# A change to a kernel

A Trainium2 kernel in raw Bass for eight cores. Each change is traced through the code before it is run; then its result is given, and at the end why.

## The inputs

From the reference program:

~~~python
kernel_name = 'mk_sandwich_d2_jaxref_1024_09c590'
~~~

The reference program's inputs, by name, type and shape, before any split over the cores:

~~~text
L0_attn_x: float32 [8, 2048, 1024]
L0_attn_q_heads: float32 [1024, 1024]
L0_attn_k_heads: float32 [1024, 1024]
L0_attn_v_heads: float32 [1024, 1024]
L0_attn_output_proj: float32 [1024, 1024]
L0_ffn_ln1_w: float32 [1024]
L0_ffn_ln2_w: float32 [1024]
L0_ffn_wqkv: float32 [1536, 1024]
L0_ffn_wo: float32 [1024, 1024]
L0_ffn_gate_w: float32 [8, 1024]
L0_ffn_w13: float32 [8, 4096, 1024]
L0_ffn_w2: float32 [8, 1024, 2048]
L1_attn_time_mix_k: float32 [1024]
L1_attn_time_mix_v: float32 [1024]
L1_attn_time_mix_r: float32 [1024]
L1_attn_W_k: float32 [1024, 1024]
L1_attn_W_v: float32 [1024, 1024]
L1_attn_W_r: float32 [1024, 1024]
L1_attn_W_o: float32 [1024, 1024]
L1_attn_time_decay: float32 [1024]
L1_attn_time_first: float32 [1024]
L1_ffn_gate_W: float32 [8, 1024]
L1_ffn_gate_b: float32 [8]
L1_ffn_wi_W: float32 [4096, 1024]
L1_ffn_wi_b: float32 [4096]
L1_ffn_wo_W: float32 [1024, 4096]
L1_ffn_wo_b: float32 [1024]
L1_ffn_lora_A: float32 [8, 4, 1024]
L1_ffn_lora_B: float32 [8, 4096, 4]
~~~

## The kernel

This version passes the check below. Parts that the changes do not touch are left out, as marked.

~~~python
import contextlib
import numpy as np
import concourse.bass as bass
import concourse.mybir as mybir
from concourse.bass_utils import run_bass_kernel_spmd
F32 = mybir.dt.float32
BF16 = mybir.dt.bfloat16
AF = mybir.ActivationFunctionType
ALU = mybir.AluOpType
AX = mybir.AxisListType
D = 1024
T = 2048
NDT = 8
CH = 512
NCH = T // CH
# ... lines 16 to 20 left out
NEXP = 8
FD4 = 4096
LN_EPS = 1e-5
NB = 23
NS = 4
SLABW = 12288
BT = 256
# ... lines 28 to 30 left out
        self.h, self.base, self.step, self.pool = h, base, step, pool
# ... lines 32 to 36 left out
        self.nc, self.es = nc, es
        self.spare, self.spare_g = [], []
        self.made = 0
        first = (nc.sbuf_base + 31) // 32 * 32
        self.room = [(first, nc.sbuf_usable_end)]
    def take(self, name, step, pool):
        if pool:
            h, base = pool.pop()
            return Sig(h, base, step, pool)
        self.made += 1
        return Sig(self.es.enter_context(self.nc.semaphore(f"{name}_{self.made}")), 0, step, pool)
    def sig(self, name, step=1):
        return self.take(name, step, self.spare)
    def gsig(self, name):
        return self.take(name, 16, self.spare_g)
    def end(self, sig, n):
        sig.pool.insert(0, (sig.h, sig.base + n * sig.step))
    def sb(self, es, name, shape, dt, high=False):
        size = 1
        for n in shape[1:]:
            size *= n
        size = (size * mybir.dt.size(dt) + 31) // 32 * 32
        gaps = [g for g in self.room if g[1] - g[0] >= size]
        if not gaps: raise MemoryError(f"{name} {size} {self.room}")
        a, b = gaps[-1] if high else gaps[0]
        at = (b - size) // 32 * 32 if high else a
        self.room.remove((a, b))
        self.room = sorted(self.room + [g for g in ((a, at), (at + size, b)) if g[1] > g[0]])
        es.callback(self.give_back, at, at + size)
        return self.nc.alloc_sbuf_tensor_at(name, shape, dt, offset=at)
# ... lines 67 to 72 left out
    def ps(self, es, name, shape, dt=F32):
        return es.enter_context(self.nc.psum_tensor(name, shape, dt))
def stage_consts(K, es, es_c):
    nc = K.nc
    K.identb = K.sb(es, "C_identb", [128, 128], BF16)
    K.eps = K.sb(es, "C_eps", [128, 1], F32)
    K.trimask = K.sb(es_c, "C_trimask", [128, 128], BF16)
    K.swapb = K.sb(es_c, "C_swapb", [128, 128], BF16)
# ... lines 81 to 88 left out
        def _(y):
            for tile, h in ((tri, tri_h), (ident, ident_h), (swap, swap_h)):
                y.dma_start(out=tile[:], in_=h).then_inc(c_ld.h, 16)
        @blk.gpsimd
        def _(g):
            g.wait_ge(*c_ld(3))
            g.tensor_copy(out=K.trimask[:], in_=tri[:])
            g.tensor_copy(out=K.identb[:], in_=ident[:])
            g.tensor_copy(out=K.swapb[:], in_=swap[:])
        @blk.vector
        def _(v):
            v.memset(K.eps[:], LN_EPS)
# ... lines 101 to 128 left out
def stage_attention(K, tag, U, wq, wk, vp, attn_o, loads, wo, copies, swap=None):
    nc = K.nc
    LAG, NE, NR = 2, 8, 3
# ... lines 132 to 139 left out
    NU = len(units)
# ... lines 141 to 159 left out
        E = [K.sb(es, f"{tag}_E{i}", [128, 2 * CH], BF16) for i in range(NE)]
# ... lines 161 to 246 left out
            def _(s_):
                for s in range(NSTEP):
                    col0 = step_of(s)[3]
                    s_.wait_ge(*sc_done(s + 1))
                    if s >= NE:
                        s_.wait_ge(*av_done(s - NE + 1))
                    s_.activation(out=both(E[s % NE], col0, CH - col0), in_=both(pss[s % 2], col0, CH - col0),
                                  func=AF.Exp, scale=0.125).then_inc(ex_done.h, 1)
# ... lines 255 to 391 left out
        self.w, self.w_ld, self.vp, self.n = w, w_ld, vp, heads * HD
        self.pv = [K.ps(es, f"{tag}_pv{i}", [128, self.n]) for i in range(2)]
        self.mm, self.out = K.sig("v_mm"), K.sig("v_out")
# ... lines 395 to 399 left out
    def project(self, t, U, i, u_ready):
        if i == 0:
            t.wait_ge(*self.w_ld(1))
        if i >= 2:
            t.wait_ge(*self.out(i - 1))
        t.wait_ge(*u_ready(i + 1))
        for h in range(0, self.n, 512):
            n = min(512, self.n)
            for dt in range(NDT):
                mm = t.matmul(self.pv[i % 2][:, h:h + n], U[:, dt * T + i * 128:dt * T + (i + 1) * 128],
                              self.w[:, dt * self.n + h:dt * self.n + h + n], start=(dt == 0), stop=(dt == NDT - 1))
        mm.then_inc(self.mm.h, 1)
# ... lines 412 to 415 left out
def stage_ln_head(K, tag, xin, dst, values, fetch):
    nc = K.nc
    NX = 4
    with contextlib.ExitStack() as es:
        xr = [K.sb(es, f"{tag}_x{i}", [128, D], F32) for i in range(NX)]
        hb = [K.sb(es, f"{tag}_h{i}", [128, D], BF16) for i in range(2)]
        ptr = [K.ps(es, f"{tag}_ptr{i}", [128, D], BF16) for i in range(2)]
        P = Pipe(K, es, tag)
# ... lines 424 to 426 left out
        V = Values(K, es, tag, values[0], wv_ld, values[2], HEADS)
        with nc.Block() as blk:
            @blk.gpsimd
            def _(g):
                g.dma_start(out=values[0][:], in_=values[1]).then_inc(wv_ld.h, 16)
                for tile, source, sig in fetch:
                    g.dma_start(out=tile[:], in_=source).then_inc(sig.h, 16)
                V.ones(g)
            @blk.sync
            def _(y):
                for i in range(NTT):
                    if i >= NX:
                        y.wait_ge(*u_done(i - NX + 1))
                    y.dma_start(out=xr[i % NX][:], in_=xin[i * 128:(i + 1) * 128, :]).then_inc(x_ld[i % NX].h, 16)
            @blk.vector
            def _(v):
                for k in range(NTT + 6):
                    if 1 <= k <= NTT:
                        P.shift(v, k - 1)
                    if k < NTT:
                        v.wait_ge(*x_ld[k % NX](k // NX + 1))
                        P.stats(v, k, xr[k % NX])
                    i = k - 6
                    if i >= 0:
                        v.wait_ge(*V.mm(i + 1))
                        out, src = V.place(i)
                        v.tensor_copy(out=out, in_=src).then_inc(V.out.h, 1)
# ... lines 454 to 471 left out
            def _(t):
                for i in range(NTT + 2):
                    if i < NTT:
                        t.wait_ge(*u_done(i + 1))
                        if i >= 2:
                            t.wait_ge(*out_done(i - 1))
                        turn_tile(t, K, ptr[i % 2], hb[i % 2], tr_done)
                    if i >= 2:
                        V.project(t, dst, i - 2, out_done)
# ... lines 481 to 487 left out
def stage_join(K, tag, xin, xnew, dst, src=None, weight=None, base=None, moe=None, u_rows=None, rms_w=None, values=None,
               fetch=(), copies=None):
    nc = K.nc
    NX = 4
    with contextlib.ExitStack() as es:
        xr = [K.sb(es, f"{tag}_x{i}", [128, D], F32) for i in range(NX)]
        hb = [K.sb(es, f"{tag}_h{i}", [128, D], BF16) for i in range(2)]
        ptr = [K.ps(es, f"{tag}_ptr{i}", [128, D], BF16) for i in range(2)]
        P, Q = Pipe(K, es, tag + "p"), Pipe(K, es, tag + "q")
# ... lines 497 to 517 left out
        if values is not None:
            V = Values(K, es, tag, *values)
# ... lines 520 to 525 left out
                def _(g):
                    for tile, source, sig in fetch:
                        g.dma_start(out=tile[:], in_=source).then_inc(sig.h, 16)
                    if values is not None:
                        for out, source in copies[0]:
                            g.dma_start(out=out, in_=source).then_inc(copies[1].h, 16)
                        V.ones(g)
            if moe is not None:
                @blk.gpsimd
                def _(g):
                    for i in range(NTT):
                        for c in range(2):
                            if i >= 3:
                                g.wait_ge(*y_add(2 * (i - 3) + c + 1))
                            g.indirect_dma_start(out=yg[c][i % 3][:], out_offset=None, in_=ys,
                                                 in_offset=bass.IndirectOffsetOnAxis(
                                                     ap=slots[:, c * NTT + i:c * NTT + i + 1], axis=0)
                                                 ).then_inc(yg_ld[c][i % 3].h, 16)
# ... lines 544 to 709 left out
def stage_wo_rms(K, tag, src, w, R, rms_w, gw_h, hrow, L, copies):
    nc = K.nc
    with contextlib.ExitStack() as es:
        wo, w_ld = w
# ... lines 714 to 722 left out
        py = [K.ps(es, f"{tag}_py{i}", [128, D]) for i in range(2)]
# ... lines 724 to 731 left out
        with nc.Block() as blk:
            @blk.gpsimd
            def _(g):
                g.dma_start(out=gw[:], in_=gw_h).then_inc(gw_ld.h, 16)
                for out, source in copies[0]:
                    g.dma_start(out=out, in_=source).then_inc(copies[1].h, 16)
# ... lines 738 to 757 left out
            def _(t):
                t.wait_ge(*w_ld(1))
                for k in range(NTT + 4):
# ... lines 761 to 777 left out
                    if i >= 0:
# ... lines 779 to 781 left out
                        for dt in range(NDT):
                            mm = t.matmul(psl[:, i * NEXP:(i + 1) * NEXP], hT[i % 2][:, dt * 128:(dt + 1) * 128],
# ... lines 784 to 806 left out
            def _(s):
                for k in range(NTT + 3):
                    if k < NTT:
# ... lines 810 to 815 left out
                        s.activation(out=ms[:, k:k + 1], in_=ms[:, k:k + 1], func=AF.Ln, scale=1.0 / D,
                                     bias=K.eps[:]).then_inc(ms_ln.h, 1)
                        s.wait_ge(*ms_ln(k + 1))
                        s.activation(out=ms[:, k:k + 1], in_=ms[:, k:k + 1], func=AF.Exp,
                                     scale=-0.5).then_inc(rr_done.h, 1)
# ... lines 821 to 850 left out
def stage_route(K, L, pri_h, route_h, w12, slots, w_idx, x_idx, casts):
# ... lines 852 to 854 left out
    with contextlib.ExitStack() as es:
# ... lines 856 to 858 left out
        M = K.sb(es, "B_M", [128, NTT * NEXP], BF16)
# ... lines 860 to 878 left out
        pri_ld, step, ex_done, rk_mm = K.sig("pri_ld", 16), K.sig("step"), K.sig("ex_done"), K.sig("rk_mm")
# ... lines 880 to 887 left out
        def cols(x, n):
# ... lines 889 to 893 left out
        with nc.Block() as blk:
            @blk.sync
            def _(y):
                y.dma_start(out=pri[:], in_=pri_h).then_inc(pri_ld.h, 16)
                y.dma_start(out=rc[:], in_=route_h).then_inc(pri_ld.h, 16)
            @blk.gpsimd
            def _(g):
                g.memset(onesb[:], 1.0).then_inc(cast_done.h, 1)
                g.wait_ge(*pri_ld(2))
                g.tensor_copy(out=trib[:], in_=strict).then_inc(cast_done.h, 1)
                g.wait_ge(*casts(NEXP * NS))
            @blk.tensor
            def _(t):
# ... lines 907 to 913 left out
                for i in range(NTT):
                    mm = t.matmul(psn[:], onesb[:], M[:, i * NEXP:(i + 1) * NEXP], start=(i == 0),
# ... lines 916 to 918 left out
                for q in range(NP):
                    mm = t.matmul(psi[:], oh_lo[:, q * 128:(q + 1) * 128], rhs[:, q * 4 * NB:(q + 1) * 4 * NB],
# ... lines 921 to 923 left out
            def _(s):
                s.wait_ge(*step(14))
                s.activation(out=w2[:], in_=m2[:], func=AF.Exp).then_inc(ex_done.h, 1)
            @blk.vector
            def _(v):
# ... lines 929 to 990 left out
                v.tensor_scalar(out=cols(rhs[:], 4 * NB)[:, :, 0:2 * NB], in0=cols(oh_hi[:], 2 * NB), scalar1=cs[:, 0:1],
                                scalar2=None, op0=ALU.mult).then_inc(oh_done.h, 1)
                v.tensor_tensor(out=cols(rhs[:], 4 * NB)[:, :, 2 * NB:4 * NB], in0=cols(oh_hi[:], 2 * NB),
                                in1=spread(ctt, NP, 2 * NB), op=ALU.mult).then_inc(oh_done.h, 1)
                v.wait_ge(*ex_done(1))
                v.tensor_scalar(out=w12[:, 0:NTT], in0=w2[:], scalar1=1.0, scalar2=None, op0=ALU.add).then_inc(step.h, 1)
# ... lines 997 to 999 left out
                v.tensor_tensor(out=w12[:, NTT:NP], in0=w2[:], in1=w12[:, 0:NTT], op=ALU.mult).then_inc(step.h, 1)
# ... lines 1001 to 1003 left out
                v.scalar_tensor_tensor(out=ids[:], in0=psi[:, 2 * NB:4 * NB], scalar=128.0, in1=ids[:], op0=ALU.mult,
                                       op1=ALU.add).then_inc(step.h, 1)
# ... lines 1006 to 1009 left out
def stage_moe(K, hrow, wbf, w_idx, x_idx, ys):
    nc = K.nc
    NX = 4
    with contextlib.ExitStack() as es:
# ... lines 1014 to 1021 left out
        py = [K.ps(es, f"M_py{i}", [128, D]) for i in range(2)]
        w_ld = [K.gsig(f"w_ld{i}") for i in range(NS)]
# ... lines 1024 to 1029 left out
        with nc.Block() as blk:
            @blk.gpsimd
            def _(g):
                for j in range(NB):
# ... lines 1034 to 1040 left out
                    for s in range(NS):
# ... lines 1042 to 1044 left out
                        g.indirect_dma_start(out=wsl[s][:], out_offset=None, in_=wbf,
                                             in_offset=bass.IndirectOffsetOnAxis(ap=w_idx[:, n:n + 1], axis=0)
                                             ).then_inc(w_ld[s].h, 16)
# ... lines 1048 to 1052 left out
            def down(t, n):
                j, s = n // NS, n % NS
                t.wait_ge(*g_done(2 * n + 2))
                for sub in range(2):
                    if s == 0 and j > 0:
                        t.wait_ge(*y_out[sub](j))
                    for h in range(2):
                        for f in range(4):
                            mm = t.matmul(py[sub][:, h * 512:(h + 1) * 512],
# ... lines 1062 to 1064 left out
                mm.then_inc(sl_done.h, 1)
            @blk.tensor
            def _(t):
                turn(t, 0)
                turn(t, 1)
                for n in range(NSL):
# ... lines 1071 to 1073 left out
                    t.wait_ge(*w_ld[s](j + 1))
                    for fp in range(2):
# ... lines 1076 to 1078 left out
                        for f in range(2):
                            for dt in range(NDT):
                                mm = t.matmul(pg[2 * m % 3][:, f * BT:(f + 1) * BT],
# ... lines 1082 to 1084 left out
                        mm.then_inc(g1_mm.h, 1)
                        if m >= 1:
                            t.wait_ge(*sil_done(m))
                        for f in range(2):
                            for dt in range(NDT):
                                o = 4096 + dt * 512 + (2 * fp + f) * 128
                                mm = t.matmul(pg[(2 * m + 1) % 3][:, f * BT:(f + 1) * BT], wsl[s][:, o:o + 128],
                                              xT[j % 2][:, dt * BT:(dt + 1) * BT], start=(dt == 0),
                                              stop=(dt == NDT - 1))
                        mm.then_inc(g3_mm.h, 1)
# ... lines 1095 to 1100 left out
            def _(s):
                for n in range(NSL + 1):
# ... lines 1103 to 1108 left out
                    if n > 0 and n % NS == 0:
# ... lines 1110 to 1113 left out
                        s.activation(out=yo[0][:], in_=py[0][:], func=AF.Identity).then_inc(y_out[0].h, 1)
            @blk.vector
            def _(v):
# ... lines 1117 to 1125 left out
                for n in range(NSL + 1):
                    j, s = n // NS, n % NS
                    if n < NSL:
                        for m in (2 * n, 2 * n + 1):
# ... lines 1130 to 1133 left out
                            v.tensor_tensor(out=gb[n % 2][:, (m % 2) * 512:(m % 2 + 1) * 512], in0=gs[m % 2][:],
                                            in1=pg[(2 * m + 1) % 3][:], op=ALU.mult).then_inc(g_done.h, 1)
# ... lines 1136 to 1143 left out
            def _(y):
                for q in range(2 * NB):
                    j, sub = q // 2, q % 2
                    y.wait_ge(*y_out[sub](j + 1))
                    y.dma_start(out=ys[q * 128:(q + 1) * 128, :], in_=yo[sub][:]).then_inc(y_st[sub].h, 16)
                for sub in range(2):
                    y.wait_ge(*y_st[sub](NB))
# ... lines 1151 to 1160 left out
def stage_router(K, U, W, pri_h, xam):
    nc = K.nc
    R4 = 32
    NC_ = NEXP + R4
    with contextlib.ExitStack() as es:
# ... lines 1166 to 1174 left out
        gw_ld, c_ld, mm_done, step = K.gsig("gw_ld"), K.sig("c_ld", 16), K.sig("mm"), K.sig("step")
        rep_done, tr_done, out_done = K.sig("rep"), K.sig("tr"), K.sig("out")
        with nc.Block() as blk:
            @blk.gpsimd
            def _(g):
                g.dma_start(out=gw[:], in_=W["gateAT"]).then_inc(gw_ld.h, 16)
            @blk.sync
            def _(y):
                y.dma_start(out=gb[:], in_=W["gate_b"]).then_inc(c_ld.h, 16)
                y.dma_start(out=pri[:], in_=pri_h).then_inc(c_ld.h, 16)
            @blk.tensor
            def _(t):
                t.wait_ge(*gw_ld(1))
                for i in range(NTT):
                    for dt in range(NDT):
# ... lines 1190 to 1192 left out
                        mm = t.matmul(psx[:, i * R4:(i + 1) * R4], u, gw[:, dt * NC_ + NEXP:(dt + 1) * NC_],
                                      start=(dt == 0), stop=(dt == NDT - 1))
                mm.then_inc(mm_done.h, 1)
# ... lines 1196 to 1205 left out
            def _(v):
                v.wait_ge(*c_ld(2))
                v.wait_ge(*mm_done(1))
                v.tensor_tensor(out=L[:], in0=psl[:], in1=gb[:], op=ALU.add).then_inc(step.h, 1)
# ... lines 1210 to 1212 left out
                v.tensor_tensor(out=xa[:].rearrange("p (t e r) -> p t e r", e=NEXP, r=4),
                                in0=psx[:].rearrange("p (t e r) -> p t e r", e=NEXP, r=4), in1=mask,
                                op=ALU.mult).then_inc(step.h, 1)
# ... lines 1216 to 1220 left out
            def _(s):
                for q in range(4):
                    s.wait_ge(*tr_done(q + 1))
                    s.activation(out=xam[:, q * 512:(q + 1) * 512], in_=ptr[q % 2][:],
                                 func=AF.Identity).then_inc(out_done.h, 1)
        for q, n in ((gw_ld, 1), (c_ld, 2), (mm_done, 1), (step, 7), (rep_done, 4), (tr_done, 4), (out_done, 4)):
            K.end(q, n)
def stage_ffn(K, U, xam, W, xin, xout):
# ... lines 1229 to 1231 left out
    with contextlib.ExitStack() as es:
# ... lines 1233 to 1241 left out
        P = Pipe(K, es, "DO")
# ... lines 1243 to 1246 left out
        with nc.Block() as blk:
            @blk.gpsimd
            def _(g):
                g.dma_start(out=bt[:], in_=W["BT4"]).then_inc(bt_ld.h, 16)
                for f in range(4):
                    g.dma_start(out=wi[:, f * 8192:(f + 1) * 8192], in_=W["wiT"][:, f * 8192:(f + 1) * 8192]
                                ).then_inc(wi_ld[f].h, 16)
                for f in range(4):
                    g.dma_start(out=wo[:, f * 8192:(f + 1) * 8192], in_=W["woT2"][:, f * 8192:(f + 1) * 8192]
                                ).then_inc(wo_ld.h, 16)
            @blk.sync
            def _(y):
                y.dma_start(out=wib[:], in_=W["wi_b_pp"]).then_inc(bias_ld.h, 16)
                y.dma_start(out=wob[:], in_=W["wo_b"]).then_inc(bias_ld.h, 16)
                for i in range(NTT):
                    if i > 0:
                        y.wait_ge(*x_st(i))
                    y.dma_start(out=x[:], in_=xin[i * 128:(i + 1) * 128, :]).then_inc(x_ld.h, 16)
                    y.wait_ge(*x_done(i + 1))
                    y.dma_start(out=xout[i * 128:(i + 1) * 128, :], in_=x[:]).then_inc(x_st.h, 16)
                y.wait_ge(*x_st(NTT))
            @blk.tensor
            def _(t):
                t.wait_ge(*bt_ld(1))
                for c in range(NCH):
                    for f in range(NF):
# ... lines 1273 to 1278 left out
                        for dt in range(NDT):
                            t.matmul(psi[n % 4][:], wi[:, o + dt * 1024:o + dt * 1024 + 128],
                                     U[:, dt * T + c * CH:dt * T + (c + 1) * CH], start=(dt == 0), stop=False)
                        q = 32 * (f // 8)
                        t.matmul(psi[n % 4][:], bt[q:q + 32, (f % 8) * 128:(f % 8 + 1) * 128],
                                 xam[q:q + 32, c * CH:(c + 1) * CH], start=False, stop=True,
# ... lines 1285 to 1287 left out
                    for j in range(CT):
# ... lines 1289 to 1291 left out
                        for h in range(2):
                            for f in range(NF):
                                if j == 0 and h == 0:
                                    t.wait_ge(*i_out(c * NF + f + 1))
                                mm = t.matmul(pso[i % 2][:, h * 512:(h + 1) * 512],
                                              inter[:, f * CH + j * 128:f * CH + (j + 1) * 128],
                                              wo[:, f * 1024 + h * 512:f * 1024 + (h + 1) * 512],
                                              start=(f == 0), stop=(f == NF - 1))
                        mm.then_inc(o_mm.h, 1)
            @blk.scalar
            def _(s):
                s.wait_ge(*bias_ld(2))
                for c in range(NCH):
                    for f in range(NF):
                        s.wait_ge(*i_mm(c * NF + f + 1))
                        s.activation(out=inter[:, f * CH:(f + 1) * CH], in_=psi[(c * NF + f) % 4][:], func=AF.Relu,
                                     bias=wib[:, f:f + 1]).then_inc(i_out.h, 1)
                    for j in range(CT):
# ... lines 1310 to 1313 left out
                        s.activation(out=x[:], in_=x[:], func=AF.Identity,
                                     bias=P.nb[:, i:i + 1]).then_inc(xb_done.h, 1)
            @blk.vector
            def _(v):
                v.wait_ge(*bias_ld(2))
                for i in range(NTT):
                    p = pso[i % 2]
                    v.wait_ge(*o_mm(i + 1))
                    v.tensor_tensor(out=p[:], in0=p[:], in1=wob[:], op=ALU.add).then_inc(b_done.h, 1)
                    v.wait_ge(*b_done(i + 1))
                    P.stats(v, i, p)
                    P.shift(v, i)
                    v.wait_ge(*xb_done(i + 1))
                    v.scalar_tensor_tensor(out=x[:], in0=p[:], scalar=P.rs[:, i:i + 1], in1=x[:], op0=ALU.mult,
                                           op1=ALU.add).then_inc(x_done.h, 1)
        P.close(K)
        for q in wi_ld:
            K.end(q, 1)
        for q, n in ((wo_ld, 4), (bt_ld, 1), (bias_ld, 2), (i_mm, NCH * NF), (i_out, NCH * NF), (o_mm, NTT),
                     (b_done, NTT), (x_ld, NTT), (x_st, NTT), (xb_done, NTT), (x_done, NTT)):
            K.end(q, n)
# ... lines 1335 to 1344 stand in the diff
                y.dma_start(out=vecs[:, 0:5 * NDT], in_=vecs_h).then_inc(v_ld.h, 16)
            @blk.scalar
            def _(s):
                s.wait_ge(*v_ld(1))
                s.activation(out=vecs[:, EW * NDT:(EW + 1) * NDT], in_=vecs[:, DEC * NDT:(DEC + 1) * NDT],
                             func=AF.Exp).then_inc(ew_done.h, 1)
# ... lines 1351 to 1501 stand in the diff
        xk, xv, xr = [K.sb(es, n, [128, NDT * T], BF16) for n in ("C_xk", "C_xv", "C_xr")]
        stage_mix(K, U, vecs, W["vecs_pp"], ((xk, TMK), (xv, TMV), (xr, TMR)))
        esu.close()
        stage_wkv(K, xk, xv, xr, vecs, W, Ybf)
def build_fused_program():
    nc = bass.Bass("TRN2", target_bir_lowering=False)
    xin = nc.dram_tensor("xin", [T, D], F32, kind="ExternalInput").ap()
    xout = nc.dram_tensor("xout", [T, D], F32, kind="ExternalOutput").ap()
    xm = [nc.dram_tensor(f"xm{i}", [T, D], F32, kind="Internal").ap() for i in range(3)]
    def weights(prefix, shapes):
        return {n: nc.dram_tensor(prefix + n, s, F32, kind="ExternalInput").ap() for n, s in shapes.items()}
    sq = [128, NDT * D]
    WA = weights("", {"wqT": sq, "wkT": sq, "wvT": sq, "woT": sq})
    skv = [128, NDT * NKV * HD]
    WB = weights("b_", {"wqT": sq, "wkT": skv, "wvT": skv, "woT": sq, "gate_wT": [128, NDT * NEXP],
                        "ln1": [128, D], "ln2": [128, D], "cosF": [128, T], "sinF": [128, T],
                        "w123": [NEXP * NS * 128, SLABW]})
    WC = weights("c_", {"wkT": sq, "wvT": sq, "wrT": sq, "woT": sq, "vecs_pp": [128, 5 * NDT]})
    WD = weights("d_", {"gateAT": [128, NDT * 40], "gate_b": [128, NTT * NEXP], "wiT": [128, 4 * 8192],
                        "woT2": [128, 4 * 8192], "BT4": [128, FD4 // 4], "wi_b_pp": [128, 32],
                        "wo_b": [128, D]})
# ... lines 1523 to 1530 left out
    with contextlib.ExitStack() as es:
        K = Kit(nc, es)
        es_ao, es_r, es_h, es_q, es_u, es_c, es_w, es_v = [contextlib.ExitStack() for _ in range(8)]
        stage_consts(K, es, es_c)
        casts = K.gsig("casts")
        wq_ld, wk_ld, wo_ld, wv_ld = [K.gsig(n) for n in ("wq_ld", "wk_ld", "wo_ld", "wv_ld")]
        attn_o = K.sb(es_ao, "A_attnO", [128, NDT * T], BF16)
        wo = K.sb(es_w, "A_wo", [128, NDT * D], BF16)
        U = K.sb(es_h, "A_U", [128, NDT * T], BF16)
        vp = K.sb(es_h, "A_vp", [128, NTT * HEADS * 96], BF16)
        wq, wk = [K.sb(es_q, n, [128, NDT * D], BF16) for n in ("A_wq", "A_wk")]
        with contextlib.ExitStack() as es_t:
            wv = K.sb(es_t, "A_wv", [128, NDT * D], BF16)
            stage_ln_head(K, "A1", xin, U, (wv, WA["wvT"], vp), ((wq, WA["wqT"], wq_ld), (wk, WA["wkT"], wk_ld)))
        stage_attention(K, "A", U, wq, wk, vp, attn_o, (wq_ld, wk_ld), (wo, WA["woT"], wo_ld), (copies[:n1], casts))
# ... lines 1546 to 1551 left out
        wq_ld2, wk_ld2 = K.gsig("wq_ld2"), K.gsig("wk_ld2")
        stage_join(K, "J1", xin, xm[0], H1, src=attn_o, weight=(wo, wo_ld), u_rows=res, rms_w=WB["ln1"],
                   values=(wv2, wv_ld, vp, NKV),
                   fetch=((wv2, WB["wvT"], wv_ld), (wk2, WB["wkT"], wk_ld2), (wq2, WB["wqT"], wq_ld2)),
# ... lines 1556 to 1560 left out
        wo_ld2 = K.gsig("wo_ld2")
# ... lines 1562 to 1576 left out
        for sig in (wq_ld, wk_ld, wo_ld, wv_ld, wq_ld2, wk_ld2, wo_ld2):
# ... lines 1578 to 1580 left out
        U = K.sb(es_u, "C_U", [128, NDT * T], BF16)
        stage_join(K, "J2", xm[0], xm[1], U, base=res, moe=(ys, slots, w12))
        es_r.close()
        Ybf = K.sb(es_h, "C_Y", [128, NDT * T], BF16)
        phase_C(K, U, es_u, WC, Ybf)
        U = K.sb(es_u, "D_U", [128, NDT * T], BF16, high=True)
# ... lines 1587 to 1596 left out
def ilv(w):
    K, M = w.shape
# ... lines 1599 to 1611 left out
def make_host_consts():
# ... lines 1613 to 1618 left out
    route = [np.triu(np.ones((128, 128), np.float32), 1), np.broadcast_to(p, (128, 128)),
             np.broadcast_to(np.tile(np.arange(8) * float(BT), NEXP), (128, 64)),
             np.broadcast_to(np.repeat(np.arange(NB), NEXP), (128, NB * NEXP)),
             np.arange(NS)[None, :] * 128 + p[:, None],
             np.broadcast_to(np.tile(np.arange(NTT), 2), (128, 2 * NTT))]
# ... lines 1624 to 1654 left out
def host_prep_C(inputs):
    vecs = np.stack([
# ... lines 1657 to 1707 left out
~~~

## The check

Each version is built for the chip and then run in the instruction-level simulator with its race detector on. The run must end, and the outputs must be finite and agree with the reference within bounds. A version can fail by a data race, a semaphore race, a deadlock, NaN or inf, wrong values, a read of memory that it has not written, or a refusal by the build. The simulator fills memory that was never written with NaN and refuses most reads of bytes that still belong to an earlier tile. The race detector takes semaphore waits and drains, with what follows from them, as order. Queue order serves between TensorE's matmuls and transposes, except in the row-tile case below; on another engine it does not order a compute instruction's write after an earlier compute instruction's read, whatever the distance. It also counts as data races, when nothing orders them, two engines on one PSUM bank and 32-partition quadrant, reads included; two matmuls from different row tiles of one tiling mode into one bank and quadrant; and two Pool instructions in which different Q7 cores both read or both write the same 16 partitions, the cores being counted from each operand's start partition. A wait on an engine's compute instruction covers its earlier compute instructions. Most reads of SBUF or PSUM bytes last written under another tensor's name are refused, padding included.

## Change 1, to the kernel above

~~~diff
--- before.py
+++ after.py
@@ -1335,10 +1335,17 @@
 TMK, TMV, TMR, DEC, FIR, EW = range(6)
 def stage_mix(K, U, vecs, vecs_h, dsts):
     nc = K.nc
+    ND = 3
     with contextlib.ExitStack() as es:
-        tmp = K.sb(es, "C_tmpm", [128, T], F32)
+        diff = [K.sb(es, f"C_diff{i}", [128, T], F32) for i in range(ND)]
         v_ld, ew_done = K.sig("vec_ld", 16), K.sig("ew_done")
-        diff, mixed = K.sig("diff"), K.sig("mixed")
+        diff_done, mix_v, mix_g, first = K.sig("diff_done"), K.sig("mix_v"), K.sig("mix_g"), K.sig("first")
+        def m_of(tmi, dt):
+            return vecs[:, tmi * NDT + dt:tmi * NDT + dt + 1]
+        def mix(eng, dst, tmi, dt):
+            o = dt * T
+            return eng.scalar_tensor_tensor(out=dst[:, o + 1:o + T], in0=diff[dt % ND][:, 1:T], scalar=m_of(tmi, dt),
+                                            in1=U[:, o:o + T - 1], op0=ALU.mult, op1=ALU.add)
         with nc.Block() as blk:
             @blk.sync
             def _(y):
@@ -1351,151 +1358,206 @@
             @blk.vector
             def _(v):
                 v.wait_ge(*v_ld(1))
-                k = 0
-                for (dst, tmi) in dsts:
-                    for dt in range(NDT):
-                        o = dt * T
-                        m = vecs[:, tmi * NDT + dt:tmi * NDT + dt + 1]
-                        if k > 0:
-                            v.wait_ge(*mixed(2 * k))
-                        v.tensor_tensor(out=tmp[:, 1:T], in0=U[:, o + 1:o + T], in1=U[:, o:o + T - 1],
-                                        op=ALU.subtract).then_inc(diff.h, 1)
-                        k += 1
-                        v.wait_ge(*diff(k))
-                        v.scalar_tensor_tensor(out=dst[:, o + 1:o + T], in0=tmp[:, 1:T], scalar=m,
-                                               in1=U[:, o:o + T - 1], op0=ALU.mult,
-                                               op1=ALU.add).then_inc(mixed.h, 1)
-                        v.tensor_scalar(out=dst[:, o:o + 1], in0=U[:, o:o + 1], scalar1=m, scalar2=None,
-                                        op0=ALU.mult).then_inc(mixed.h, 1)
-        for q, n in ((v_ld, 1), (ew_done, 1), (diff, 3 * NDT), (mixed, 6 * NDT)):
+                for dst, tmi in dsts:
+                    v.tensor_tensor(out=dst[:].rearrange("p (d t) -> p d t", t=T)[:, :, 0],
+                                    in0=U[:].rearrange("p (d t) -> p d t", t=T)[:, :, 0],
+                                    in1=vecs[:, tmi * NDT:(tmi + 1) * NDT], op=ALU.mult).then_inc(first.h, 1)
+                for dt in range(NDT):
+                    o = dt * T
+                    if dt >= ND:
+                        v.wait_ge(*mix_v(2 * (dt - ND + 1)))
+                        v.wait_ge(*mix_g(dt - ND + 1))
+                    v.tensor_tensor(out=diff[dt % ND][:, 1:T], in0=U[:, o + 1:o + T], in1=U[:, o:o + T - 1],
+                                    op=ALU.subtract).then_inc(diff_done.h, 1)
+                    v.wait_ge(*diff_done(dt + 1))
+                    for dst, tmi in dsts[:2]:
+                        mix(v, dst, tmi, dt).then_inc(mix_v.h, 1)
+            @blk.gpsimd
+            def _(g):
+                g.wait_ge(*v_ld(1))
+                for dt in range(NDT):
+                    g.wait_ge(*diff_done(dt + 1))
+                    mix(g, *dsts[2], dt).then_inc(mix_g.h, 1)
+        for q, n in ((v_ld, 1), (ew_done, 1), (diff_done, NDT), (mix_v, 2 * NDT), (mix_g, NDT), (first, 3)):
             K.end(q, n)
 def stage_wkv(K, xk, xv, xr, vecs, W, Ybf):
     nc = K.nc
+    H = T // 2
+    NU = 2 * NDT
+    RMIN = 60.0
     with contextlib.ExitStack() as es:
-        wk, wv, wr = [K.sb(es, n, [128, NDT * 128], BF16) for n in ("C_wk", "C_wv", "C_wr")]
-        kd = [K.sb(es, f"C_kd{i}", [128, T], F32) for i in range(2)]
-        vd = [K.sb(es, f"C_vd{i}", [128, T], F32) for i in range(2)]
-        ekv = K.sb(es, "C_ekv", [128, T], F32)
-        pst = K.sb(es, "C_pst", [128, T + 1], F32)
-        nst = K.sb(es, "C_nst", [128, T + 1], F32)
-        A1 = K.sb(es, "C_A1", [128, T], F32)
-        rb = K.sb(es, "C_rd", [128, T], BF16)
-        pmm = [K.ps(es, f"C_pmm{i}", [128, CH]) for i in range(2)]
-        w_ld = [K.gsig(f"w_ld{i}") for i in range(3)]
-        mm_done, kvr_out, ek_done, ekv_done = K.sig("mm"), K.sig("kvr_out"), K.sig("ek"), K.sig("ekv")
-        step, so_in, eo_done, sc_in = K.sig("step"), K.sig("so_in"), K.sig("eo_done"), K.sig("sc_in")
-        ec_done, den_done, cv_done = K.sig("ec_done"), K.sig("den_done"), K.sig("cv_done")
-        ln_done, rcp_done, y_done = K.sig("ln_done"), K.sig("rcp_done"), K.sig("y_done")
-        A2 = pst[:, 0:T]
-        STEPS = 10
+        w = [[K.sb(es, f"C_w{n}{i}", [128, NDT * 128], BF16) for i in range(2)] for n in "kvr"]
+        names = ("wkT", "wvT", "wrT")
+        ek, nst = K.sb(es, "C_ek", [128, H], F32), K.sb(es, "C_nst", [128, H + 1], F32)
+        pst = [K.sb(es, f"C_pst{i}", [128, H + 1], F32) for i in range(2)]
+        vs, E, ep, num, er, den = [[K.sb(es, f"C_{n}{i}", [128, H], F32) for i in range(2)]
+                                   for n in ("vs", "E", "ep", "num", "er", "den")]
+        rmin = K.sb(es, "C_rmin", [128, 1], F32)
+        pk = [K.ps(es, f"C_pk{i}", [128, H]) for i in range(2)]
+        pv, pr = K.ps(es, "C_pv", [128, H]), K.ps(es, "C_pr", [128, H])
+        w_ld = [[K.gsig(f"w_ld{n}{i}") for i in range(2)] for n in range(3)]
+        k_mm, v_mm, r_mm = K.sig("k_mm"), K.sig("v_mm"), K.sig("r_mm")
+        ek_done, vs_done, rl_done, er_done = K.sig("ek_done"), K.sig("vs_done"), K.sig("rl_done"), K.sig("er_done")
+        ep_done, e_done, ln_done, rec_done = K.sig("ep_done"), K.sig("e_done"), K.sig("ln_done"), K.sig("rec_done")
+        ekv_done, ev_done, y_done = K.sig("ekv_done"), K.sig("ev_done"), K.sig("y_done")
+        col_done, p_done, d_done, cl_done = K.sig("col_done"), K.sig("p_done"), K.sig("d_done"), K.sig("cl_done")
+        n_done, q_done, m_done = K.sig("n_done"), K.sig("q_done"), K.sig("m_done")
+        den_done, dd_done, num_done, c_done = K.sig("den_done"), K.sig("dd_done"), K.sig("num_done"), K.sig("c_done")
+        def cols_until(n):
+            return 5 * (n // 2) + 3 * (n % 2)
         with nc.Block() as blk:
             @blk.gpsimd
             def _(g):
-                for dt in range(NDT):
-                    for i, (w, name) in enumerate(((wk, "wkT"), (wv, "wvT"), (wr, "wrT"))):
-                        if dt > 0:
-                            g.wait_ge(*mm_done((dt - 1) * 12 + 4 * (i + 1)))
-                        g.dma_start(out=w[:], in_=W[name][:, dt * 1024:(dt + 1) * 1024]
-                                    ).then_inc(w_ld[i].h, 16)
-                    g.wait_ge(*ek_done(dt + 1))
-                    g.tensor_tensor(out=ekv[:], in0=ekv[:], in1=vd[dt % 2][:],
-                                    op=ALU.mult).then_inc(ekv_done.h, 1)
-                    g.wait_ge(*den_done(dt + 1))
-                    g.tensor_tensor(out=ekv[:], in0=ekv[:], in1=vd[dt % 2][:],
-                                    op=ALU.mult).then_inc(cv_done.h, 1)
+                def load(dt):
+                    if dt >= 2:
+                        g.wait_ge(*r_mm(2 * (dt - 1)))
+                    for i in range(3):
+                        g.dma_start(out=w[i][dt % 2][:], in_=W[names[i]][:, dt * 1024:(dt + 1) * 1024]
+                                    ).then_inc(w_ld[i][dt % 2].h, 16)
+                def past(n):
+                    g.wait_ge(*ek_done(n + 1))
+                    g.wait_ge(*vs_done(n + 1))
+                    g.tensor_tensor(out=ek[:], in0=ek[:], in1=vs[n % 2][:], op=ALU.mult).then_inc(ekv_done.h, 1)
+                load(0)
+                load(1)
+                past(0)
+                for n in range(NU):
+                    dt, h = n // 2, n % 2
+                    if h == 0 and 1 <= dt < NDT - 1:
+                        load(dt + 1)
+                    g.wait_ge(*e_done(n + 1))
+                    if n >= 2:
+                        g.wait_ge(*y_done(n - 1))
+                    g.tensor_tensor(out=num[n % 2][:], in0=E[n % 2][:], in1=vs[n % 2][:],
+                                    op=ALU.mult).then_inc(ev_done.h, 1)
+                    if n + 1 < NU:
+                        past(n + 1)
+                    g.wait_ge(*num_done(n + 1))
+                    g.wait_ge(*rec_done(n + 1))
+                    g.tensor_tensor(out=Ybf[:, dt * T + h * H:dt * T + (h + 1) * H], in0=num[n % 2][:],
+                                    in1=den[n % 2][:], op=ALU.mult).then_inc(y_done.h, 1)
             @blk.tensor
             def _(t):
-                for dt in range(NDT):
-                    for i, (w, src) in enumerate(((wk, xk), (wv, xv), (wr, xr))):
-                        t.wait_ge(*w_ld[i](dt + 1))
-                        for c in range(NCH):
-                            n = dt * 12 + i * 4 + c
-                            if n >= 2:
-                                t.wait_ge(*kvr_out(n - 1))
-                            for di in range(NDT):
-                                mm = t.matmul(pmm[c % 2][:], w[:, di * 128:(di + 1) * 128],
-                                              src[:, di * T + c * CH:di * T + (c + 1) * CH],
-                                              start=(di == 0), stop=(di == NDT - 1))
-                            mm.then_inc(mm_done.h, 1)
+                def project(ps, i, src, n):
+                    dt, h = n // 2, n % 2
+                    for c in range(2):
+                        for di in range(NDT):
+                            mm = t.matmul(ps[:, c * CH:(c + 1) * CH], w[i][dt % 2][:, di * 128:(di + 1) * 128],
+                                          src[:, di * T + h * H + c * CH:di * T + h * H + (c + 1) * CH],
+                                          start=(di == 0), stop=(di == NDT - 1))
+                    return mm
+                for n in range(NU):
+                    if n % 2 == 0:
+                        for i in range(3):
+                            t.wait_ge(*w_ld[i][n // 2 % 2](n // 4 + 1))
+                    if n >= 2:
+                        t.wait_ge(*d_done(n - 1))
+                        t.wait_ge(*ek_done(n - 1))
+                    project(pk[n % 2], 0, xk, n).then_inc(k_mm.h, 1)
+                    if n >= 1:
+                        t.wait_ge(*vs_done(n))
+                    project(pv, 1, xv, n).then_inc(v_mm.h, 1)
+                    if n >= 1:
+                        t.wait_ge(*rl_done(n))
+                    project(pr, 2, xr, n).then_inc(r_mm.h, 1)
             @blk.scalar
             def _(s):
-                for dt in range(NDT):
-                    i2 = dt % 2
-                    for i in range(3):
-                        if i == 0 and dt >= 2:
-                            s.wait_ge(*y_done(dt - 1))
-                        if i == 2 and dt >= 1:
-                            s.wait_ge(*y_done(dt))
-                        for c in range(NCH):
-                            cols = slice(c * CH, (c + 1) * CH)
-                            s.wait_ge(*mm_done(dt * 12 + i * 4 + c + 1))
-                            if i < 2:
-                                s.activation(out=(kd, vd)[i][i2][:, cols], in_=pmm[c % 2][:],
-                                             func=AF.Identity).then_inc(kvr_out.h, 1)
-                            else:
-                                s.activation(out=rb[:, cols], in_=pmm[c % 2][:],
-                                             func=AF.Sigmoid).then_inc(kvr_out.h, 1)
-                    s.wait_ge(*kvr_out(dt * 12 + 12))
-                    s.activation(out=ekv[:], in_=kd[i2][:], func=AF.Exp).then_inc(ek_done.h, 1)
-                    s.wait_ge(*so_in(dt + 1))
-                    s.activation(out=A2, in_=A2, func=AF.Exp).then_inc(eo_done.h, 1)
-                    s.wait_ge(*sc_in(dt + 1))
-                    s.activation(out=ekv[:], in_=ekv[:], func=AF.Exp).then_inc(ec_done.h, 1)
-                    s.activation(out=A1[:], in_=A1[:], func=AF.Exp, scale=-1.0).then_inc(ec_done.h, 1)
-                    s.wait_ge(*den_done(dt + 1))
-                    s.activation(out=A2, in_=A2, func=AF.Ln).then_inc(ln_done.h, 1)
-                    s.wait_ge(*ln_done(dt + 1))
-                    s.activation(out=A2, in_=A2, func=AF.Exp, scale=-1.0).then_inc(rcp_done.h, 1)
+                def take(n):
+                    s.wait_ge(*k_mm(n + 1))
+                    if n >= 1:
+                        s.wait_ge(*n_done(n))
+                    s.activation(out=ek[:], in_=pk[n % 2][:], func=AF.Exp).then_inc(ek_done.h, 1)
+                    s.wait_ge(*v_mm(n + 1))
+                    if n >= 2:
+                        s.wait_ge(*ev_done(n - 1))
+                    s.activation(out=vs[n % 2][:], in_=pv[:], func=AF.Identity).then_inc(vs_done.h, 1)
+                    s.wait_ge(*r_mm(n + 1))
+                    if n >= 2:
+                        s.wait_ge(*dd_done(n - 1))
+                    s.activation(out=er[n % 2][:], in_=pr[:], func=AF.Relu, bias=rmin[:]).then_inc(rl_done.h, 1)
+                    s.wait_ge(*rl_done(n + 1))
+                    s.activation(out=er[n % 2][:], in_=er[n % 2][:], func=AF.Exp, scale=-1.0,
+                                 bias=rmin[:]).then_inc(er_done.h, 1)
+                s.wait_ge(*c_done(1))
+                take(0)
+                for n in range(NU):
+                    a = 1 - n % 2
+                    s.wait_ge(*p_done(n + 1))
+                    if n >= 2:
+                        s.wait_ge(*num_done(n - 1))
+                    s.activation(out=ep[n % 2][:, a:H], in_=pst[n % 2][:, a:H], func=AF.Exp,
+                                 scale=-1.0).then_inc(ep_done.h, 1)
+                    s.wait_ge(*cl_done(n + 1))
+                    s.activation(out=E[n % 2][:], in_=E[n % 2][:], func=AF.Exp).then_inc(e_done.h, 1)
+                    if n + 1 < NU:
+                        take(n + 1)
+                    s.wait_ge(*dd_done(n + 1))
+                    s.activation(out=den[n % 2][:], in_=den[n % 2][:], func=AF.Ln).then_inc(ln_done.h, 1)
+                    s.wait_ge(*ln_done(n + 1))
+                    s.activation(out=den[n % 2][:], in_=den[n % 2][:], func=AF.Exp, scale=-1.0).then_inc(rec_done.h, 1)
             @blk.vector
             def _(v):
-                for dt in range(NDT):
-                    i2, k = dt % 2, dt * STEPS
-                    dec = vecs[:, DEC * NDT + dt:DEC * NDT + dt + 1].broadcast_to((128, T))
-                    ew = vecs[:, EW * NDT + dt:EW * NDT + dt + 1].broadcast_to((128, T))
+                v.memset(rmin[:], RMIN).then_inc(c_done.h, 1)
+                for n in range(NU):
+                    dt, h, b = n // 2, n % 2, n % 2
+                    dec = vecs[:, DEC * NDT + dt:DEC * NDT + dt + 1].broadcast_to((128, H))
+                    ew = vecs[:, EW * NDT + dt:EW * NDT + dt + 1].broadcast_to((128, H))
                     u = vecs[:, FIR * NDT + dt:FIR * NDT + dt + 1]
-                    if dt > 0:
-                        v.wait_ge(*y_done(dt))
-                    v.memset(pst[:, 0:1], -1.0e30).then_inc(step.h, 1)
-                    v.memset(nst[:, 0:1], 0.0).then_inc(step.h, 1)
-                    v.wait_ge(*ekv_done(dt + 1))
-                    v.tensor_tensor_scan(out=pst[:, 1:T + 1], data0=dec, data1=kd[i2][:],
-                                         initial=-1.0e30, op0=ALU.add, op1=ALU.max).then_inc(step.h, 1)
-                    v.tensor_tensor_scan(out=nst[:, 1:T + 1], data0=ew, data1=ekv[:],
-                                         initial=0.0, op0=ALU.mult, op1=ALU.add).then_inc(step.h, 1)
-                    v.wait_ge(*step(k + 3))
-                    v.scalar_tensor_tensor(out=A1[:], in0=kd[i2][:], scalar=u, in1=pst[:, 0:T],
-                                           op0=ALU.add, op1=ALU.max).then_inc(step.h, 1)
-                    v.wait_ge(*step(k + 5))
-                    v.tensor_tensor(out=A2, in0=pst[:, 0:T], in1=A1[:],
-                                    op=ALU.subtract).then_inc(step.h, 1)
-                    v.wait_ge(*step(k + 6))
-                    v.tensor_scalar(out=A2, in0=A2, scalar1=-30.0, scalar2=None,
-                                    op0=ALU.max).then_inc(so_in.h, 1)
-                    v.scalar_tensor_tensor(out=ekv[:], in0=kd[i2][:], scalar=u, in1=A1[:],
-                                           op0=ALU.add, op1=ALU.subtract).then_inc(step.h, 1)
-                    v.wait_ge(*step(k + 7))
-                    v.tensor_scalar(out=ekv[:], in0=ekv[:], scalar1=-30.0, scalar2=None,
-                                    op0=ALU.max).then_inc(sc_in.h, 1)
-                    v.wait_ge(*eo_done(dt + 1))
-                    v.wait_ge(*ec_done(2 * dt + 2))
-                    v.scalar_tensor_tensor(out=A2, in0=A2, scalar=1e-9, in1=ekv[:],
-                                           op0=ALU.add, op1=ALU.add).then_inc(den_done.h, 1)
-                    v.tensor_tensor(out=A1[:], in0=A1[:], in1=nst[:, 0:T], op=ALU.mult).then_inc(step.h, 1)
-                    v.wait_ge(*step(k + 8))
-                    v.wait_ge(*cv_done(dt + 1))
-                    v.tensor_tensor(out=A1[:], in0=A1[:], in1=ekv[:], op=ALU.add).then_inc(step.h, 1)
-                    v.wait_ge(*step(k + 9))
-                    v.wait_ge(*rcp_done(dt + 1))
-                    v.tensor_tensor(out=A1[:], in0=A1[:], in1=A2, op=ALU.mult).then_inc(step.h, 1)
-                    v.wait_ge(*step(k + 10))
-                    v.tensor_tensor(out=Ybf[:, dt * T:(dt + 1) * T], in0=A1[:], in1=rb[:],
-                                    op=ALU.mult).then_inc(y_done.h, 1)
-        for q in w_ld:
-            K.end(q, NDT)
-        for q, n in ((mm_done, 12), (kvr_out, 12), (ek_done, 1), (ekv_done, 1), (step, STEPS), (so_in, 1),
-                     (eo_done, 1), (sc_in, 1), (ec_done, 2), (den_done, 1), (cv_done, 1), (ln_done, 1),
-                     (rcp_done, 1), (y_done, 1)):
-            K.end(q, n * NDT)
+                    p = pst[b]
+                    if n >= 2:
+                        v.wait_ge(*ep_done(n - 1))
+                        v.wait_ge(*num_done(n - 1))
+                    if n >= 1:
+                        v.wait_ge(*q_done(n))
+                    if h == 0:
+                        v.memset(p[:, 0:1], -1.0e30).then_inc(col_done.h, 1)
+                        v.memset(nst[:, 0:1], 0.0).then_inc(col_done.h, 1)
+                        v.memset(ep[b][:, 0:1], 0.0).then_inc(col_done.h, 1)
+                    else:
+                        v.tensor_copy(out=p[:, 0:1], in_=pst[0][:, H:H + 1]).then_inc(col_done.h, 1)
+                        v.tensor_copy(out=nst[:, 0:1], in_=nst[:, H:H + 1]).then_inc(col_done.h, 1)
+                    v.wait_ge(*col_done(cols_until(n + 1)))
+                    v.wait_ge(*k_mm(n + 1))
+                    v.tensor_tensor_scan(out=p[:, 1:H + 1], data0=dec, data1=pk[b][:], initial=p[:, 0:1], op0=ALU.add,
+                                         op1=ALU.max).then_inc(p_done.h, 1)
+                    v.wait_ge(*p_done(n + 1))
+                    if n >= 2:
+                        v.wait_ge(*ev_done(n - 1))
+                    v.scalar_tensor_tensor(out=E[b][:], in0=pk[b][:], scalar=u, in1=p[:, 0:H], op0=ALU.add,
+                                           op1=ALU.subtract).then_inc(d_done.h, 1)
+                    v.wait_ge(*d_done(n + 1))
+                    v.tensor_scalar(out=E[b][:], in0=E[b][:], scalar1=30.0, scalar2=-30.0, op0=ALU.min,
+                                    op1=ALU.max).then_inc(cl_done.h, 1)
+                    v.wait_ge(*ekv_done(n + 1))
+                    v.tensor_tensor_scan(out=nst[:, 1:H + 1], data0=ew, data1=ek[:], initial=nst[:, 0:1], op0=ALU.mult,
+                                         op1=ALU.add).then_inc(n_done.h, 1)
+                    v.wait_ge(*e_done(n + 1))
+                    if n >= 2:
+                        v.wait_ge(*y_done(n - 1))
+                    v.tensor_scalar(out=den[b][:], in0=E[b][:], scalar1=1.0, scalar2=1e-9, op0=ALU.max,
+                                    op1=ALU.mult).then_inc(m_done.h, 1)
+                    v.wait_ge(*n_done(n + 1))
+                    v.wait_ge(*ep_done(n + 1))
+                    v.tensor_tensor(out=ep[b][:, 1 - h:H], in0=ep[b][:, 1 - h:H], in1=nst[:, 1 - h:H],
+                                    op=ALU.mult).then_inc(q_done.h, 1)
+                    v.wait_ge(*m_done(n + 1))
+                    v.scalar_tensor_tensor(out=den[b][:], in0=den[b][:], scalar=1.0, in1=E[b][:], op0=ALU.add,
+                                           op1=ALU.add).then_inc(den_done.h, 1)
+                    v.wait_ge(*ev_done(n + 1))
+                    v.wait_ge(*q_done(n + 1))
+                    v.tensor_tensor(out=num[b][:], in0=num[b][:], in1=ep[b][:], op=ALU.add).then_inc(num_done.h, 1)
+                    v.wait_ge(*den_done(n + 1))
+                    v.wait_ge(*er_done(n + 1))
+                    v.scalar_tensor_tensor(out=den[b][:], in0=er[b][:], scalar=1.0, in1=den[b][:], op0=ALU.add,
+                                           op1=ALU.mult).then_inc(dd_done.h, 1)
+        for i in range(3):
+            for b in range(2):
+                K.end(w_ld[i][b], NDT // 2)
+        K.end(c_done, 1)
+        K.end(col_done, cols_until(NU))
+        for q in (k_mm, v_mm, r_mm, ek_done, vs_done, rl_done, er_done, ep_done, e_done, ln_done, rec_done, ekv_done,
+                  ev_done, y_done, p_done, d_done, cl_done, n_done, q_done, m_done, den_done, dd_done, num_done):
+            K.end(q, NU)
 def phase_C(K, U, esu, W, Ybf):
     with contextlib.ExitStack() as es:
         vecs = K.sb(es, "C_vecs", [128, 6 * NDT], F32)
~~~

### Trace

1. Hunks in order.
- stage_mix allocation: `C_tmpm` becomes three `C_diff{i}` [128, T] F32; semaphores `diff_done`, `mix_v`, `mix_g`, `first`.
- stage_mix vector: column 0 of each dst by three strided multiplies; one subtract per dt, shared by three mixes.
- stage_mix gpsimd: new block, mixes `dsts[2]`.
- stage_wkv allocation: half rows H=1024, NU=16 units; six weight tiles, `ek`, `nst`, two `pst`, twelve [128, H] tiles, `rmin`; PSUM `pk[0..1]`, `pv`, `pr`; 6 gsigs and 24 sigs.
- stage_wkv gpsimd, tensor, scalar, vector streams: rewritten. The closing K.end lists follow.

2. stage_mix slots. At dt=3 the vector engine waits `mix_v(2)` and `mix_g(1)` before rewriting diff[0]; these are the two vector mixes and one Pool mix of dt=0. At dt=7, `mix_v(10)` and `mix_g(5)` cover dt=4, which used diff[1]=diff[7%3]. Both engines wait `diff_done(dt + 1)` before reading. The mix writes columns o+1..o+T-1 and the `first` op writes column o, so the writes are disjoint. The Ew activation writes the EW columns of vecs, while the mixes read only TMK, TMV and TMR. Final counts are 8, 16, 8 and 3, matching K.end.

3. Mix operands. Each `scalar_tensor_tensor` takes SBUF tensors from partition 0 and an fp32 [128,1] scalar, and the Pool one touches no PSUM. The strided `first` operands have eight elements each. No reach past the 16384 columns arises.

4. Space in stage_wkv. Weights 6*2048=12288; ek 4096; nst 4128; pst 8256; twelve tiles 49152; rmin 32; sum 77952. With xk, xv, xr and Ybf (131072), identb 256, eps 32 and vecs 192 the total is 209504. Against about 208 KiB that leaves about 3300 bytes. The old stage needed 75840, so growth is 2112 bytes. A first-fit split over the freed U gap could strand up to 4000 bytes (32768 - 12288 - 4096 - 3*4128 = 4000), so the sum alone does not settle it. Where earlier tiles lie and what `sbuf_usable_end` is stand in left-out lines or outside the code; a refusal cannot be shown.

5. PSUM size. pk is 2*4096 bytes, pv and pr 4096 each: 16 KiB per partition, exactly eight banks. Each matmul writes 512 columns, one bank. This fits if no earlier PSUM tile is live; stage tiles are opened in per-stage stacks.

6. Arithmetic. Old: m=max(k+u,p), den=exp(p-m)+1e-9+exp(k+u-m). New: everything divided by exp(p-m), giving E=exp(clamp(k+u-p)), den=1+E+1e-9*max(E,1), num=exp(-p)*nst+E*v. This agrees apart from clamp tails. The gate: Relu(r+60), then exp(-x+60) is exp(-max(r,-60)), and (1+exp(-r))*den is the divisor. At t=0, p=-1e30, E is e^30, and ep column 0 is memset to 0 and kept, since the activation and the `1 - h` multiply begin at column 1. The product stays finite for ordinary r.

7. Carry between halves. At n=1 the vector copies pst[0][:,H] into pst[1][:,0] and nst[:,H] into nst[:,0] after `q_done(1)`, which follows the last read of nst. At n=2 it waits `ep_done(1)`, `num_done(1)` and `q_done(2)` before the memsets. cols_until gives 3, 5, 8, and 40 at n=16, matching 3+2 per pair.

8. Reuse of the shared tiles. ek(n) is rewritten by scalar after `n_done(n)`. vs(n) waits `ev_done(n-1)`; the past multiply on vs(n-2) came earlier in Pool's stream than that ev multiply, and a wait on an engine's compute instruction covers its earlier compute instructions. den(n) waits `y_done(n-1)`, E(n) waits `ev_done(n-1)`, er(n) waits `dd_done(n-1)`. E's other vector readers, m and den at n-2, were waited through m_done and den_done. All closed.

9. Progress. At unit n, scalar needs p_done and cl_done, which vector gives from k_mm alone; then take(n+1) needs n_done(n+1), which needs ekv_done(n+1), issued by Pool one trip before. Pool's past(n+1) needs ek_done(n+2), from take(n+1). Tensor at n=2 needs `d_done(1)` and `ek_done(1)`, both already due. The last trip skips take and past. No cycle is seen. w_ld counts: dt=6 waits for value 4 (n//4+1 with n=12), and each slot gets four loads; K.end(…, NDT // 2) agrees.

10. PSUM overwrites. pk[n%2] is rewritten after d_done and ek_done of n-2, which covers the vector's scan and d and the scalar's read. pv waits vs_done(n), pr waits rl_done(n). These readers are one engine each, so pv and pr have only tensor and scalar, properly ordered.

11. Does anything order the two readers of pk? Scalar: `s.wait_ge(*k_mm(n + 1))`, then for n≥1 `n_done(n)`, then `s.activation(out=ek[:], in_=pk[n % 2][:], func=AF.Exp)`. Vector: `v.wait_ge(*col_done(...))`, `v.wait_ge(*k_mm(n + 1))`, then `v.tensor_tensor_scan(... data1=pk[b][:] ...)`, then after p_done the `scalar_tensor_tensor` with `in0=pk[b][:]`. Different engines, same two banks, all four quadrants.

12. Unit 0 by hand. Scalar waits `c_done(1)`, from the first vector memset, and `k_mm(1)`. Vector waits col_done(3) on its own memsets and the same `k_mm(1)`. Both are released by one matmul completion and read pk[0] together. The vector stream waits for nothing after ek until `ekv_done(1)`, which stands after both the scan and d. The scalar stream first waits `p_done(1)` after take(0). So neither direction has an edge. The Trainium skill's PSUM page says two reads by ScalarE and VectorE in one bank and quadrant raise PSUM_COLLISION, and the check counts reads as well.

13. A later unit. At n=1, ek(1) waits `n_done(1)`, which follows p(0) and d(0), not p(1) or d(1). Vector's scan(1) follows `q_done(1)` and k_mm(2); q(0) needs ep_done(1) and n_done(1), neither of which implies ek(1). The pair is unordered again, on pk[1].

14. Forecast. The unordered ACT and DVE reads of pk are met in the first unit of stage_wkv and need no special schedule. The tight SBUF total is a possible build refusal that the printed lines do not prove. Mix, carries, semaphore counts and values hold. The expected first failure is a data race through a PSUM bank conflict.

Verdict before the run: it fails with a data race (chance of passing: 5 in 100).

### Result

The version was refused by the build.

~~~text
ValueError: I-24222: Engine Pool is invalid for TensorScalarPtr instruction. Must be DVE. A scalar_tensor_tensor runs only on the Vector engine (DVE), and the compiler refuses the program. Use nc.vector.scalar_tensor_tensor
  line 1565, in phase_C: stage_mix(K, U, vecs, W["vecs_pp"], ((xk, TMK), (xv, TMV), (xr, TMR)))
  line 1375, in stage_mix: @blk.gpsimd
  line 1380, in _: mix(g, *dsts[2], dt).then_inc(mix_g.h, 1)
  line 1347, in mix: return eng.scalar_tensor_tensor(out=dst[:, o + 1:o + T], in0=diff[dt % ND][:, 1:T], scalar=m_of(tmi, dt),
~~~

## Trying a fix

The message refuses `scalar_tensor_tensor` on Pool: line 1347 is the return in `mix`, reached from `mix(g, *dsts[2], dt)` at 1380, which the change added. Steps 1 and 3 let it pass. Pool needs an instruction that it has. The old `stage_wkv` already multiplies there with `tensor_tensor`, so the mix becomes a multiply by the broadcast column, in place in `diff`, then an add. The product must wait for both vector mixes, `mix_v(2 * (dt + 1))`, and the add for the product. No other printed Pool line uses the form. A move to Vector would drop the Pool share. Steps 11 to 13 also hold: ScalarE and VectorE read `pk` unordered. The same patch makes `ek` wait for `d_done(n + 1)`, which covers scan and subtraction.

~~~diff
--- before.py
+++ after.py
@@ -1341,4 +1341,5 @@
         v_ld, ew_done = K.sig("vec_ld", 16), K.sig("ew_done")
         diff_done, mix_v, mix_g, first = K.sig("diff_done"), K.sig("mix_v"), K.sig("mix_g"), K.sig("first")
+        scaled = K.sig("scaled")
         def m_of(tmi, dt):
             return vecs[:, tmi * NDT + dt:tmi * NDT + dt + 1]
@@ -1378,6 +1379,14 @@
                 for dt in range(NDT):
                     g.wait_ge(*diff_done(dt + 1))
-                    mix(g, *dsts[2], dt).then_inc(mix_g.h, 1)
-        for q, n in ((v_ld, 1), (ew_done, 1), (diff_done, NDT), (mix_v, 2 * NDT), (mix_g, NDT), (first, 3)):
+                    g.wait_ge(*mix_v(2 * (dt + 1)))
+                    dst, tmi = dsts[2]
+                    o, d = dt * T, diff[dt % ND][:, 1:T]
+                    g.tensor_tensor(out=d, in0=d, in1=m_of(tmi, dt).broadcast_to((128, T - 1)),
+                                    op=ALU.mult).then_inc(scaled.h, 1)
+                    g.wait_ge(*scaled(dt + 1))
+                    g.tensor_tensor(out=dst[:, o + 1:o + T], in0=d, in1=U[:, o:o + T - 1],
+                                    op=ALU.add).then_inc(mix_g.h, 1)
+        for q, n in ((v_ld, 1), (ew_done, 1), (diff_done, NDT), (mix_v, 2 * NDT), (mix_g, NDT), (first, 3),
+                     (scaled, NDT)):
             K.end(q, n)
 def stage_wkv(K, xk, xv, xr, vecs, W, Ybf):
@@ -1467,4 +1476,5 @@
                     if n >= 1:
                         s.wait_ge(*n_done(n))
+                    s.wait_ge(*d_done(n + 1))
                     s.activation(out=ek[:], in_=pk[n % 2][:], func=AF.Exp).then_inc(ek_done.h, 1)
                     s.wait_ge(*v_mm(n + 1))
~~~

Pool keeps only `tensor_tensor` here, and `mix_g` still signals the last use of a `diff` slot; `scaled` ends at 8. The `ek` wait closes no cycle: Vector reaches the subtraction of a unit using only results that ScalarE and Pool give before that `take`. No SBUF is added. Left open are the tight first-fit space in `stage_wkv`, Pool's acceptance of the broadcast and mixed types, and any fault in the rewritten stage that the refusal hid. Chance of passing: 73 in 100.

The patched version passed the check.

The passing run confirms that Pool's `tensor_tensor` takes the broadcast column and mixed types; it was not run on a chip. The patch cures the fault. Given up: Pool's multiply no longer overlaps the two vector mixes of its `dt`, nor `ek`'s Exp that unit's scan and subtraction. The `ek` wait, untested alone, is not proven. The forecast's "using only results that ScalarE and Pool give" omits TensorE's: `v.wait_ge(*k_mm(n + 1))`.

## Why change 1 failed

The rule that decides the case comes from the message: a `scalar_tensor_tensor` runs only on the Vector engine. The refusal falls while the block is being built, so no schedule, size or semaphore value matters. Before the change, `stage_mix` issued its mixes on `v` alone, and Pool's work in `stage_wkv` was `tensor_tensor` and loads.

On a chip. The build refuses this version, so no program exists and nothing reaches a chip.

The trace in hindsight. Step 3 went wrong. It took the Pool `scalar_tensor_tensor` as legal because it has "an fp32 [128,1] scalar, and the Pool one touches no PSUM". It checked operands and memory and never whether Pool has the instruction. The printed code gave a hint: every other printed `scalar_tensor_tensor` is issued on `v`, while Pool's printed compute uses `tensor_copy`, `tensor_tensor` and `memset`. The Trainium skill's GPSIMD page names `memset` and `tensor_copy` as common Pool operations and discusses `tensor_tensor`.

Steps 11 to 13 found a second fault, which the refusal kept from being run. The waits bear it out: nothing orders ScalarE's Exp and the vector scan of `pk`. The patched version orders them, but no run shows the fault by itself.

Step 4 recounts correctly: the sum is 77952, and the total is 209504 of about 208 KiB. The passing run shows that the gaps also hold the tiles.

Step 1 miscounts: the new `stage_wkv` makes 25 signals with `K.sig`, not 24, namely the 23 in the last `K.end` loop plus `c_done` and `col_done`. Step 9 says that the vector engine gives `p_done` and `cl_done` "from k_mm alone", which holds only for unit 0: later units also wait `q_done(n)` and, from n=2, `ep_done(n - 1)`, `num_done(n - 1)` and `ev_done(n - 1)`. Neither slip bears on the refusal. Step 14 repeats the error of step 3 when it says that the mix holds, and so it forecast a data race where the build refused.

To carry over. When a change moves an instruction to another engine, whether directly or through a helper with an engine parameter, check that the engine accepts that very instruction before checking its operands; here `scalar_tensor_tensor` belongs to the Vector engine only.
